# A change to a kernel

A Trainium2 kernel in raw Bass. Each change is traced through the code before it is run; then its result is given, and at the end why.

## The kernel

This version passes the check below. Parts that the changes do not touch are left out, as marked.

~~~python
import concourse.bass as bass
import concourse.mybir as mybir
from concourse.alu_op_type import AluOpType as ALU
from contextlib import ExitStack
def gnn_kernel(nc, x, src, dst, edge_attr, edge_type, rel_weight, w1, b1, w2, b2, out):
    fp32, i32 = mybir.dt.float32, mybir.dt.int32
    ACT = mybir.ActivationFunctionType
    X = mybir.AxisListType.X
    ENG = mybir.EngineType
    P = 128
    N, D = x.shape
    E, F = edge_attr.shape
    R = rel_weight.shape[0]
    T = 8
    GE = T * P
    G = -(-E // GE)
    LAST = E - GE
    DUP = GE * (G - 1) - LAST
    SKIP = DUP // P
    HG = G // 2
    U = 8
    V = 4
    B = 4
    NIT = G // U
# ... lines 25 to 28 left out
    NP = G // 2
    T2 = T // 2
    Q = 2 * T2
    CP, CI = 120, 4
    CN = CP * CI
    NC = NIT - 1
    LP, LI = 125, 4
    LN0 = NC * CN
    NCOL = NC * CI + LI
    AC = 4
    NA = NC // AC + 2
    KA = D + 1
    ACCN = N + P
    BP = 125
    NT = E // P
    AHEAD = U
    EG = 6
    NWL = 2 + 4 + T + 4
    GB = G + B
    PG = 2
    NK = NA + EG // PG
    FAR = float(1 << 20)
# ... lines 51 to 57 stand in the diff
        def sb(name, shape, dt):
            return ctx.enter_context(nc.sbuf_tensor(name, shape, dt))
        def sem(name):
            return ctx.enter_context(nc.semaphore(name))
        def dram(name, shape, dt):
            return nc.dram_tensor(name, shape, dt, kind="Internal").ap()
        h_table = dram("h_table", (N, D), fp32)
        p_table = dram("p_table", (N, D), fp32)
        q_table = dram("q_table", (N + P, D), fp32)
        SROWS = P * (-(-(N + P) // P))
        sums0 = dram("sums0", (SROWS, KA), fp32)
        sums1 = dram("sums1", (SROWS, KA), fp32)
        acc = sb("acc", [P, ACCN], fp32)
        xs = sb("xs", [P, NCOL, D], fp32)
        src_tab = sb("src_tab", [P, G, T], i32)
        key0 = sb("key0", [P, G + 1, T], fp32)
        key1 = sb("key1", [P, GB, T], fp32)
        key_w = sb("key_w", [P, GB], fp32)
        head_rel = sb("head_rel", [HG, 2, T], fp32)
        head_f = sb("head_f", [HG, 2, P], fp32)
        base_row = sb("base_row", [1, G], i32)
        heads_i = sb("heads_i", [Q, NP, 2], i32)
        heads_f = sb("heads_f", [Q, NP, 2], fp32)
        key_p = sb("key_p", [P, NP, 2], fp32)
        place = sb("place", [P, 2, 2 * W1], fp32)
        nodes_t = sb("nodes_t", [P, 2 * D], fp32)
        spread = sb("spread", [Q, P], fp32)
        spread_first = sb("spread_first", [Q, P], fp32)
# ... lines 86 to 91 stand in the diff
        relus = sb("relus", [P, 2, T, KA], fp32)
        q_blk = sb("q_blk", [P, 2, T * D], fp32)
        z_blk = sb("z_blk", [P, T * D], fp32)
        z_slot = sb("z_slot", [P, U, KA], fp32)
        blocks = sb("blocks", [P, T], fp32)
        one_row = sb("one_row", [1, P], fp32)
        b1_row = sb("b1_row", [1, 2, 2, D], fp32)
        attr = sb("attr", [P, U, T * F], fp32)
        attr_t = sb("attr_t", [2 * T * F, U // 2, P], fp32)
        q_win = sb("q_win", [P, V, D], fp32)
        stage = sb("stage", [P, LP * LI], fp32)
        xc = sb("xc", [P, LI, D], fp32)
        sq = sb("sq", [P, LI, D], fp32)
        h = sb("h", [P, LI, D], fp32)
        h_t = sb("h_t", [P, LI // 2, LP], fp32)
        pq_out = sb("pq_out", [P, 2, LI, D], fp32)
        stat = sb("stat", [P, 4, LI], fp32)
        stat_a = sb("stat_a", [P, NK, 4, AC * CI], fp32)
        first_src = sb("first_src", [EG * T, P], i32)
        first_f = sb("first_f", [EG * T, P], fp32)
        ident = sb("ident", [P, P], fp32)
        iota_i = sb("iota_i", [P, C0], i32)
# ... lines 114 to 182 left out
        chunk_nodes, last_nodes = Nodes(CP, CI, 7, 7), Nodes(LP, LI, 0, 1)
# ... lines 184 to 192 left out
        src_float = sem("src_float")
        offsets_made = sem("offsets_made")
        keys_made = sem("keys_made")
        bad_made = sem("bad_made")
        bad_summed = sem("bad_summed")
        flag_made = sem("flag_made")
        prep_turned = sem("prep_turned")
        prep_copied = sem("prep_copied")
        centered_a = sem("centered_a")
        squared_a = sem("squared_a")
        var_made_a = sem("var_made_a")
        std_made_a = sem("std_made_a")
        rstd_made_a = sem("rstd_made_a")
        first_in = sem("first_in")
        first_float = sem("first_float")
        first_turned = sem("first_turned")
        first_idx = sem("first_idx")
        zero_made = sem("zero_made")
        acc_cleared = sem("acc_cleared")
        h_made_a = sem("h_made_a")
        h_stored = [sem(f"h_stored_{b}") for b in range(XR)]
# ... lines 214 to 222 stand in the diff
        heads_in = sem("heads_in")
        heads_float = sem("heads_float")
        key_turned = sem("key_turned")
        key_copied = sem("key_copied")
        typed = sem("typed")
        nodes_copied = sem("nodes_copied")
        place_made = sem("place_made")
        placed = sem("placed")
        window_added = sem("window_added")
        layer0_summed = sem("layer0_summed")
        staged = sem("staged")
        turned = sem("turned")
        x_added = sem("x_added")
        x_added_sum = sem("x_added_sum")
        rstd_made = sem("rstd_made")
        centered = sem("centered")
        squared = sem("squared")
        var_made = sem("var_made")
        std_made = sem("std_made")
        h_made = sem("h_made")
        h_turned = sem("h_turned")
# ... lines 244 to 248 left out
        q_in = [sem(f"q_in_{u}") for u in range(V)]
# ... lines 250 to 263 left out
        pre_added = sem("pre_added")
# ... lines 265 to 272 left out
        sc = {(k, n): sem(f"scattered{n}_{k}") for n in range(2)
              for k in ("consts", "cleared", "zeroed", "ids", "gathered", "dst_float", "turned", "turn_copied", "made",
                        "masked", "summed", "placed", "added", "back_in", "back_turned", "back_copied", "chain")}
        waited = {e: sem(f"waited_{n}") for e, n in ((ENG.SP, "sync"), (ENG.Pool, "gpsimd"), (ENG.DVE, "vector"), (ENG.PE, "tensor"))}
        block = ctx.enter_context(nc.Block())
        class Chain:
            def __init__(self, eng, s, wait=None):
                self.eng, self.s, self.at, self.n = eng, s, 0, 0
                self.wait = wait or (lambda eng, s, value: eng.wait_ge(s, value))
            def __call__(self, ins):
                self.n += 1
                ins.then_inc(self.s, 1)
                self.wait(self.eng, self.s, self.at + self.n)
            def enter(self, i, k):
                self.before = self.at + self.n
                self.at, self.n, self.k = self.before + i * k, 0, k
            def leave(self, turns):
                assert self.n == self.k, (self.n, self.k)
                self.at, self.n = self.before + turns * self.k, 0
        def group_rows(v):
            spans = ((0, HG * GE), (HG * GE, (HG + EVEN) * GE), ((HG + EVEN) * GE, (G - 1) * GE), (LAST, E))
            return [v[a:b].rearrange("(g e) -> g e", e=GE) for a, b in spans]
        def back(it, u, n):
# ... lines 296 to 303 stand in the diff
        def node_rows(v, c):
            if isinstance(c, int) and c == NC:
                return v[LN0:N, :].rearrange("(p i) d -> p i d", i=LI)
            return v[0:LN0, :].rearrange("(c p i) d -> c p i d", p=CP, i=CI)[bass.ds(c, 1)].rearrange("c p i d -> p (c i) d")
        def piece(k):
            if k == NA - 1:
                return LP, slice(NC * CI, NCOL), lambda v: node_rows(v, NC)
            first, end = k * AC, min((k + 1) * AC, NC)
            rows_of = lambda v: v[first * CN:end * CN, :].rearrange("(c p i) d -> p c i d", p=CP, i=CI)
            return CP, slice(first * CI, end * CI), rows_of
        def normed(k):
            if k >= NA:
                v = rows[:, (k - NA) * PG:(k - NA + 1) * PG].rearrange("p u t d -> p (u t) d")
                return P, PG * T, v, v, sq_first
            p, cols, _ = piece(k)
            n = cols.stop - cols.start
            return p, n, xs[0:p, cols, :], xc_a[k % XR][0:p, 0:n, :], sq_a[k % 2][0:p, 0:n, :]
        def by_chunk(v, k):
            return v if k == NA - 1 else v.rearrange("p (c i) d -> p c i d", i=CI)
        def all_chunks(eng, chunk):
            with eng.Fori(0, NC) as c:
                chunk(c, chunk_nodes)
        def scattered_loads(sp, n):
# ... lines 327 to 329 left out
            def tile(t, first):
                for v, to in ((src, s_src), (dst, s_dst), (edge_type, s_typ)):
                    sp.dma_start(to, v[bass.ds(first, P)].rearrange("(p a) -> p a", a=1)).then_inc(sc["ids", n], 16)
                sp.dma_start(s_attr[:, 0:F], edge_attr[bass.ds(first, P), :]).then_inc(sc["ids", n], 16)
# ... lines 334 to 336 left out
            with sp.Fori(1, NT) as t:
# ... lines 338 to 342 left out
            with sp.Fori(0, N // BP) as i:
                wait_apart(sp, sc["back_turned", n], i + 1)
                sp.dma_start(s_back[0:BP, :], sums[bass.ds(i * BP, BP), :]).then_inc(sc["back_in", n], 16)
        def scattered_gathers(pool, n):
# ... lines 347 to 356 left out
            def tile(t):
                wait_apart(pool, sc["ids", n], 64 * (t + 1))
                pool.indirect_dma_start(rows[:, 0, 0, :], None, (h_table, p_table)[n],
                                        bass.IndirectOffsetOnAxis(ap=s_src, axis=0)).then_inc(sc["gathered", n], 16)
                if n == 1:
                    pool.indirect_dma_start(s_q, None, q_table,
                                            bass.IndirectOffsetOnAxis(ap=s_dst, axis=0)).then_inc(sc["gathered", n], 16)
                wait_apart(pool, sc["placed", n], t + 1)
                pool.indirect_dma_start(sums, bass.IndirectOffsetOnAxis(ap=s_out_i, axis=0), s_comb, None,
                                        compute_op=ALU.add).then_inc(sc["added", n], 16)
            with pool.Fori(0, NT) as t:
                tile(t)
            tile(NT)
        def scattered_copies(act, n):
# ... lines 371 to 376 left out
            with act.Fori(0, NT) as t:
                tile(t)
            tile(NT)
        def scattered_products(pe, n):
# ... lines 381 to 398 left out
            with pe.Fori(0, NT) as t:
                tile(t)
            tile(NT)
            pe.sem_inc(sc["back_turned", n], 1)
            with pe.Fori(0, N // BP) as i:
# ... lines 404 to 406 left out
        def scattered_sums(dve, n):
            chain = Chain(dve, sc["chain", n])
            chain(dve.memset(acc[:], 0.0))
            dve.sem_inc(sc["cleared", n], 1)
            dve.wait_ge(sc["consts", n], 6)
            chain(dve.tensor_copy(s_spare, s_spare_i))
            def tile(t, valid):
                dve.wait_ge(sc["ids", n], 64 * (t + 1))
                chain(dve.tensor_copy(s_dstf, s_dst))
                dve.sem_inc(sc["dst_float", n], 1)
# ... lines 417 to 440 left out
            with dve.Fori(0, NT) as t:
# ... lines 442 to 445 left out
            dve.sem_inc(sc["back_copied", n], 1)
            with dve.Fori(0, N // BP) as i:
                dve.wait_ge(sc["back_turned", n], i + 2)
                dve.tensor_copy(acc[0:KA, bass.ds(i * BP, BP)], ps[0:KA, 5, 0:BP]).then_inc(sc["back_copied", n], 1)
            dve.wait_ge(sc["back_copied", n], N // BP + 1)
        @block.sync
        def _(sp):
# ... lines 453 to 469 left out
                n = part.shape[0]
                sp.dma_start(base_row[0:1, g:g + n], part.rearrange("(a g) e -> a g e", a=1)[:, :, 0],
                             allow_slow_non_contiguous=True).then_inc(base_in, 16)
                g += n
            of_pairs = dst[0:(NP - 1) * 2 * GE].rearrange("(m q h e) -> q m h e", q=Q, h=2, e=P)[:, :, :, 0]
            for h in range(2):
                sp.dma_start(heads_i[:, 0:NP - 1, h], of_pairs[:, :, h], allow_slow_non_contiguous=True).then_inc(heads_in, 16)
            for b, first in ((0, (G - 2) * GE), (1, LAST)):
                sp.dma_start(heads_i[b * T2:(b + 1) * T2, NP - 1, :], dst[first:first + GE].rearrange("(q h e) -> q h e", h=2, e=P)[:, :, 0],
                             allow_slow_non_contiguous=True).then_inc(heads_in, 16)
            for k in range(NA):
                p, cols, rows_of = piece(k)
                sp.wait_ge(h_made_a, k + 1)
                sp.dma_start(rows_of(h_table), by_chunk(xc_a[k % XR][0:p, 0:cols.stop - cols.start, :], k)).then_inc(h_stored[k % XR], 16)
            sp.wait_ge(consts_made, 6)
            sp.dma_start(q_table[N:N + P, :], zrows[:]).then_inc(q_stored, 16)
            sp.sem_inc(p_stored, 16)
            def store_pq(c, nodes):
                wait_apart(sp, pq_copied, c + 2)
                for a, (table, stored) in enumerate(((p_table, p_stored), (q_table[0:N, :], q_stored))):
# ... lines 490 to 527 stand in the diff
                    sp.wait_ge(rows_in[u], 16 * T)
                scattered_loads(sp, 0)
                all_chunks(sp, store_pq)
            store_pq(NC, last_nodes)
            def store_out(c, nodes):
                wait_apart(sp, out_added, c + 2)
                cols = slice(NC * CI, NCOL) if nodes is last_nodes else bass.ds(c * CI, CI)
                sp.dma_start(node_rows(out, c), xs[0:nodes.p, cols, :]).then_inc(out_stored, 16)
            sp.wait_ge(base_in, IDS)
            sp.wait_ge(q_stored, 16 * (NC + 2))
            with sp.If(fits > 0):
                def attr_of(edges):
                    return edge_attr[edges, :].rearrange("(g t p) f -> p (g t) f", p=P, t=T)
                def attr_rows(a, b):
                    return attr[:, a:b, :].rearrange("p u (t f) -> p (u t) f", t=T)
                def load_attr(g, k):
                    sp.dma_start(attr_rows(k * B, (k + 1) * B), attr_of(bass.ds(g * GE, B * GE))).then_inc(attr_in[k], 16)
                def load_last_attr():
                    first, k = (G - B) * GE, U // B - 1
                    sp.dma_start(attr_rows(k * B, U - 1), attr_of(slice(first, first + (B - 1) * GE))).then_inc(tail_in, 16)
                    sp.wait_ge(tail_in, 16)
                    sp.dma_start(attr_rows(U - 1, U), attr_of(slice(LAST, E))).then_inc(attr_in[k], 16)
                def load_idx(g, k):
                    sp.dma_start(idx[:, k * B:(k + 1) * B, :], src_tab[:, bass.ds(g, B), :]).then_inc(batch_in[k], 16)
                def load_q(g, v):
                    _, bases = nc.values_load_multi_w_load_instructions(
                        base_row[0:1, bass.ds(g, 2)], engines=[ENG.SP], min_val=0, max_val=N - 1,
# ... lines 555 to 595 stand in the diff
                all_chunks(sp, store_out)
            store_out(NC, last_nodes)
            sp.wait_ge(out_stored, 16 * (NC + 1))
        @block.gpsimd
        def _(pool):
            for v in (ident[:], again[:], spread[:], spread_first[:]):
                pool.memset(v, 0.0).then_inc(pool_chain, 1)
            pool.memset(blocks[:], 1.0).then_inc(pool_chain, 1)
            pool.wait_ge(pool_chain, 5)
            pool.affine_select(out=blocks[:], in_=blocks[:], compare_op=ALU.is_ge, fill=0.0, base=0,
                               pattern=[[-W0, T]], channel_multiplier=1).then_inc(pool_chain, 1)
            pool.affine_select(out=ident[:], in_=ident[:], compare_op=ALU.not_equal, fill=1.0, base=0,
                               pattern=[[-1, P]], channel_multiplier=1).then_inc(consts_made, 1)
            pool.iota(iota_i[:], pattern=[[1, C0]], base=0, channel_multiplier=0).then_inc(consts_made, 1)
            pool.wait_ge(pool_chain, 6)
            pool.affine_select(out=blocks[:], in_=blocks[:], compare_op=ALU.is_ge, fill=0.0, base=W0 - 1,
                               pattern=[[W0, T]], channel_multiplier=-1).then_inc(consts_made, 1)
            pool.memset(one_row[:], 1.0).then_inc(consts_made, 1)
            pool.memset(zrows[:], 0.0).then_inc(consts_made, 1)
            pool.affine_select(out=again[:], in_=again[:], compare_op=ALU.not_equal, fill=FAR, base=-(HG - 1),
                               pattern=[[0, DUP]], channel_multiplier=1).then_inc(consts_made, 1)
# ... lines 617 to 622 left out
                               pattern=[[-T2, 2], [0, P // 2]], channel_multiplier=1).then_inc(consts_made, 1)
            pool.iota(by_first(slot_row_i[:]), pattern=[[P, 2], [1, P // 2]], base=0, channel_multiplier=0).then_inc(consts_made, 1)
            pool.wait_ge(consts_made, 10)
            def gather(table, u, t, s, of=None):
                at = idx[:, u, t:t + 1] if of is None else src_tab[:, of, t:t + 1]
                pool.indirect_dma_start(rows[:, u, t, :], None, table,
                                        bass.IndirectOffsetOnAxis(ap=at, axis=0)).then_inc(s, 16)
            pool.wait_ge(first_idx, 1)
            for u in range(EG):
                for t in range(T):
                    gather(x, u, t, rows_in[u])
            pool.wait_ge(flag_made, 1)
            fits = pool.value_load(flag[0:1, 0:1], min_val=0, max_val=1)
            for b in range(XR):
                pool.wait_ge(h_stored[b], 16 * len(range(b, NA, XR)))
            with pool.If(fits > 0):
                pool.wait_ge(prep_copied, 4)
                for u in range(EG, U):
                    for t in range(T):
                        gather(h_table, u, t, rows_in[u], of=u)
                for u in range(U):
# ... lines 644 to 660 stand in the diff
            with pool.Else():
# ... lines 662 to 673 stand in the diff
                            wait_apart(pool, batch_in[u // B], 16 * (it + NIT - 1))
# ... lines 675 to 682 stand in the diff
                pool.wait_ge(p_stored, 16 * (NC + 2))
                pool.wait_ge(q_stored, 16 * (NC + 2))
                scattered_gathers(pool, 1)
        @block.scalar
        def _(act):
            act.sem_inc(relu_made, AHEAD)
            act.sem_inc(pq_copied, 1)
            act.wait_ge(blocks_cleared, 2)
            loads = [(w_types[h * D:(h + 1) * D, :, h * D:(h + 1) * D], rel_weight.rearrange("r k m -> k r m")) for h in range(2)]
            loads += [(w1ab[half * D:(half + 1) * D, half, a * D:(a + 1) * D], w1[a * D:(a + 1) * D, :])
                      for half in range(2) for a in range(2)]
            loads += [(w_attr[j * F:(j + 1) * F, j, :], w1[2 * D:2 * D + F, :]) for j in range(T)]
            loads += [(b1_row[:, i, 1, :], b1.rearrange("(a m) -> a m", a=1)) for i in range(2)]
            loads += [(w2b[0:D, :], w2), (w2b[D:KA, :], b2.rearrange("(a m) -> a m", a=1))]
            assert len(loads) == NWL
            def load_weights(k):
                for to, v in loads[k * NWL // (NA - 1):(k + 1) * NWL // (NA - 1)]:
                    act.dma_start(to, v).then_inc(weights_in, 16)
            def copy_table(n):
                table, a, half = (src_tab, key0, key1)[n // 4], n // 2 % 2, n % 2
                act.wait_ge(prep_turned, n + 1)
                act.copy(table[:, a * HG:(a + 1) * HG, half * 4:half * 4 + 4].rearrange("p g t -> p t g"),
                         ps[:, n % 4, 0:4 * HG].rearrange("p (t g) -> p t g", g=HG)).then_inc(prep_copied, 1)
            def norm(k, first, end):
                if k < end:
                    p, n, _, xcv, sqv = normed(k)
# ... lines 709 to 735 left out
            act.copy(key_w[:, 0:G], ps[:, 0, 0:G]).then_inc(prep_copied, 1)
# ... lines 737 to 740 left out
            def stage_sums(c, nodes):
                act.wait_ge(turned, c + 1)
                act.copy(stage[0:D, 0:nodes.p * nodes.n],
                         acc[0:D, (slice(LN0, N) if nodes is last_nodes else bass.ds(c * CN, CN))]).then_inc(staged, 1)
# ... lines 745 to 773 left out
            with act.If(fits > 0):
                def group(it, u):
                    g = it * U + u
                    m = it * (U // 2) + u // 2
                    if u % 2 == 0:
                        act.wait_ge(typed, AHEAD + m - 1)
                    for half in range(2):
                        act.wait_ge(slots_summed, 2 * AHEAD + 2 * g + half + 1)
# ... lines 782 to 784 left out
                def copy_nodes(m):
                    act.wait_ge(typed, AHEAD + m + 1)
# ... lines 787 to 793 left out
                def turn_of_groups(it, last=False):
                    for u in range(U):
                        group(it, u)
                        if u % 2 == 0:
                            copy_nodes(it * (U // 2) + u // 2 - 1)
                        if u == 4:
                            act.wait_ge(window_added, AHEAD + it * U + DONE)
                            stage_sums(it - 1, chunk_nodes)
                        if u == 5:
                            square_rows(it - 1, chunk_nodes)
                        if u == 6:
                            take_root(it - 1, chunk_nodes)
                        if u == 7 and not last:
                            copy_ht(it - 1, chunk_nodes)
                            copy_pq(it - 1, chunk_nodes)
                with act.Fori(1, NIT - 1) as it:
                    turn_of_groups(it)
                turn_of_groups(NIT - 1, last=True)
                copy_nodes(NP - 1)
                copy_ht(NC - 1, chunk_nodes)
# ... lines 814 to 816 left out
                copy_pq(NC - 1, chunk_nodes)
# ... lines 818 to 824 left out
            def chunk_out(c, nodes):
                act.wait_ge(out_made, c + 1)
                act.copy(stage[0:KA, 0:nodes.p * nodes.n],
                         acc[0:KA, (slice(LN0, N) if nodes is last_nodes else bass.ds(c * CN, CN))]).then_inc(out_staged, 1)
            with act.If(fits > 0):
                def copy_attr(it, u):
                    act.wait_ge(group_turned, AHEAD + it * (U // 2) + u // 2 + 1)
# ... lines 832 to 835 left out
                def copy_relu(it, u):
                    act.wait_ge(pre_added, AHEAD + it * U + u + 1)
                    act.activation(relu_rows[:, u % 2, :], presum[:, u % 2, 0:T * D], ACT.Relu).then_inc(relu_made, 1)
                def step(it, u, first=False):
                    if not first or u >= 1:
                        copy_relu(*back(it, u, 1))
# ... lines 842 to 852 left out
                with act.Fori(1, NIT) as it:
                    for u in range(U):
                        step(it, u)
                        if u == 5:
                            act.wait_ge(z_added, AHEAD + it * U + DONE)
                            chunk_out(it - 1, chunk_nodes)
                copy_relu(NIT - 1, U - 1)
# ... lines 860 to 866 left out
        def _(dve):
# ... lines 868 to 875 left out
            dve.sem_inc(blocks_cleared, 1)
            dve.memset(key0[:, G, :], FAR)
            dve.memset(key1[:, G:GB, :], FAR)
            dve.memset(key_w[:, G:GB], FAR)
            dve.memset(relus[:, :, :, D:KA], 1.0)
            dve.sem_inc(out_added, 1)
# ... lines 882 to 886 left out
            def check_edges():
# ... lines 888 to 906 left out
                dve.sem_inc(bad_made, 1)
            def norm(k, first, end):
                if k < end:
                    p, n, xv, xcv, _ = normed(k)
                    if k < NA:
                        dve.wait_ge(x_in[k], 16)
                    else:
                        for u in range((k - NA) * PG, (k - NA + 1) * PG):
                            dve.wait_ge(rows_in[u], 16 * T)
# ... lines 916 to 920 left out
                if first < k <= end:
                    p, n, _, _, sqv = normed(k - 1)
                    dve.wait_ge(squared_a, k)
                    dve.tensor_reduce(stat_a[0:p, k - 1, 1, 0:n], sqv, X, ALU.add).then_inc(var_made_a, 1)
                if k > first + 1:
                    p, n, _, xcv, _ = normed(k - 2)
# ... lines 927 to 960 left out
            def make_onehot0(g, b):
                dve.wait_ge(slots_summed, 2 * AHEAD + 2 * g - 2)
                dve.tensor_tensor(onehot[:, b], key0[:, bass.ds(g, 1), :].rearrange("p a (t c) -> p (a t) c", c=1).broadcast_to([P, T, C0]),
# ... lines 964 to 972 left out
            def add_sums(c, nodes):
                p, n = nodes.p, nodes.n
                xv = xs[0:p, (slice(NC * CI, NCOL) if nodes is last_nodes else bass.ds(c * CI, CI)), :]
# ... lines 976 to 1000 left out
            with dve.If(fits > 0):
                dve.sem_inc(window_added, AHEAD)
# ... lines 1003 to 1007 left out
                def add_windows(m):
                    _, bases = nc.values_load_multi_w_load_instructions(
                        base_row[0:1, bass.ds(2 * m, 2)], engines=[ENG.DVE], min_val=0, max_val=N - 1,
                        skip_runtime_bounds_check_because="dst holds nodes' numbers")
                    dve.wait_ge(placed, m + 1)
                    for b in range(2):
                        window = acc[0:D, bass.ds(bases[b], W1)]
                        if b == 1:
                            dve.wait_ge(window_added, AHEAD + 2 * m + 1)
                        dve.tensor_tensor(window, window, win_ps[:, b * W1:(b + 1) * W1], ALU.add).then_inc(window_added, 1)
                def make_place(m):
                    dve.tensor_tensor(place[:], key_p[:, bass.ds(m, 1), :].rearrange("p a (h c) -> p (a h) c", c=1).broadcast_to([P, 2, 2 * W1]),
                                      iota_ps.rearrange("p (a c) -> p a c", a=1).broadcast_to([P, 2, 2 * W1]), ALU.is_equal).then_inc(place_made, 1)
                def step(it, u, first=False):
                    k = it * U + u
                    if not first or u >= 1:
                        make_onehot0(k + 1, (u + 1) % 2)
                        if not first and u in (5, 6, 7):
                            (add_sums, sum_squares, make_h)[u - 5](it - 1, chunk_nodes)
# ... lines 1027 to 1034 left out
                with dve.Fori(1, NIT) as it:
# ... lines 1036 to 1038 left out
                dve.wait_ge(window_added, AHEAD + G)
                dve.sem_inc(layer0_summed, 1)
            with dve.Else():
                dve.wait_ge(acc_cleared, 4)
                scattered_sums(dve, 0)
                dve.sem_inc(layer0_summed, 1)
                all_chunks(dve, chunk_pq)
            chunk_pq(NC, last_nodes)
            def chunk_out(c, nodes):
                xv = xs[0:nodes.p, (slice(NC * CI, NCOL) if nodes is last_nodes else bass.ds(c * CI, CI)), :]
# ... lines 1049 to 1051 left out
            with dve.If(fits > 0):
                dve.sem_inc(pre_added, AHEAD)
                def make_onehots(m, k):
                    dve.tensor_tensor(oh1[:, k * B:(k + 1) * B, :].rearrange("p u (t w) -> p (u t) w", w=W0),
                                      key1[:, bass.ds(m * B, B), :].rearrange("p u (t w) -> p (u t) w", w=1).broadcast_to([P, B * T, W0]),
                                      iota_f[:, 0:W0].rearrange("p (a w) -> p a w", a=1).broadcast_to([P, B * T, W0]), ALU.is_equal).then_inc(onehot1, 1)
                def make_placers(m, k):
                    dve.tensor_tensor(placer[:, k * B:(k + 1) * B, :],
                                      key_w[:, bass.ds(m * B, B)].rearrange("p (u c) -> p u c", c=1).broadcast_to([P, B, P]),
# ... lines 1061 to 1064 left out
                def add_rows(it, u):
                    dve.wait_ge(pre_made, AHEAD + it * U + u + 1)
                    skipped = (isinstance(it, int) and it == NIT - 1) + 1 if u == U - 1 else 0
                    dve.wait_ge(rows_in[u], 16 * T * (NIT + it + 1) - 16 * SKIP * skipped)
                    dve.tensor_tensor(presum[:, u % 2, 0:T * D], pre_ps[:, u % 2, :], rows[:, u].rearrange("p t d -> p (t d)"), ALU.add).then_inc(pre_added, 1)
                by_tile = lambda v: v.rearrange("p (t d) -> p t d", d=D)
                own_tile = blocks[:].rearrange("p (t a) -> p t a", a=1).broadcast_to([P, T, D])
                def mask_z(it, u):
                    dve.wait_ge(z_made, AHEAD + it * U + u + 1)
# ... lines 1074 to 1077 left out
                def add_window(it, u):
                    g = it * U + u
                    _, (base,) = nc.values_load_multi_w_load_instructions(
                        base_row[0:1, bass.ds(g, 1)], engines=[ENG.DVE], min_val=0, max_val=N - 1,
                        skip_runtime_bounds_check_because="dst holds nodes' numbers")
                    window = acc[0:KA, bass.ds(base, W1N)]
# ... lines 1084 to 1089 left out
                def step(it, u, first=False):
                    if not first or u >= 1:
                        add_rows(*back(it, u, 1))
                    if first and u == 1:
                        count_edges(1, 0)
                    if not first or u >= 2:
                        mask_z(*back(it, u, 2))
                    if not first or u >= 3:
                        add_window(*back(it, u, 3))
                    if not first or u >= 2:
                        reduce_z(*back(it, u, 2))
# ... lines 1101 to 1108 left out
                    if not first and u == 7:
                        chunk_out(it - 1, chunk_nodes)
# ... lines 1111 to 1113 left out
                dve.memset(acc[:], 0.0).then_inc(z_added, AHEAD)
                for u in range(U):
                    step(0, u, first=True)
                with dve.Fori(1, NIT) as it:
                    for u in range(U):
                        step(it, u)
                add_rows(NIT - 1, U - 1)
                mask_z(NIT - 1, U - 2)
                add_window(NIT - 1, U - 3)
                reduce_z(NIT - 1, U - 2)
                wait_apart(dve, z_slotted, G - 1)
                mask_z(NIT - 1, U - 1)
                add_window(NIT - 1, U - 2)
                reduce_z(NIT - 1, U - 1)
                add_window(NIT - 1, U - 1)
                dve.wait_ge(z_added, AHEAD + G)
                dve.sem_inc(layer1_summed, 1)
            with dve.Else():
                scattered_sums(dve, 1)
                dve.sem_inc(layer1_summed, 1)
# ... lines 1134 to 1136 left out
        def _(pe):
            for s, n in ((slots_summed, 2 * AHEAD), (typed, AHEAD), (pre_made, AHEAD), (z_made, AHEAD), (group_turned, AHEAD),
                         (turned, 1), (h_turned, 1), (pq_made, 1), (out_made, 1)):
                pe.sem_inc(s, n)
# ... lines 1141 to 1163 left out
            def turn_sums(c, nodes):
                pe.wait_ge(staged, c + 1)
                if nodes is chunk_nodes:
# ... lines 1167 to 1198 left out
            with pe.If(fits > 0):
# ... lines 1200 to 1203 left out
                def sum_slots(g, it, u, first):
# ... lines 1205 to 1210 left out
                    pe.wait_ge(rows_in[u], 16 * T * (it + 1) - (16 * SKIP if isinstance(g, int) and g == G - 1 else 0))
                    for t in range(T):
                        last = pe.matmul(slot_ps[t % 2 * D:(t % 2 + 1) * D, b, t // 2, :], rows[:, u, t, :], onehot[:, b, t, :], start=True, stop=True)
                        if t % 4 == 3:
                            last.then_inc(slots_summed, 1)
# ... lines 1216 to 1237 left out
                def turn_of_groups(it, last=False):
                    for u in range(U):
                        step(it, u)
                        if u == 4:
                            turn_sums(it - 1, chunk_nodes)
                        if u == 7 and not last:
                            turn_h(it - 1, chunk_nodes)
                            multiply_h(it - 1, chunk_nodes)
                with pe.Fori(1, NIT - 1) as it:
                    turn_of_groups(it)
                turn_of_groups(NIT - 1, last=True)
                apply_types(NP - 1, (NP - 1) % 2)
                turn_h(NC - 1, chunk_nodes)
                place_nodes(NP - 1)
                turn_sums(NC, last_nodes)
                multiply_h(NC - 1, chunk_nodes)
# ... lines 1254 to 1265 left out
            with pe.If(fits > 0):
# ... lines 1267 to 1276 left out
                def pick_q(it, u):
                    if u % B == 0:
                        wait_apart(pe, onehots_copied, it * 4 + u // B * 2 + 2)
                    pe.wait_ge(q_in[u % V], 16 * (it * (U // V) + u // V + 1))
                    pe.matmul(q_ps, placer_t[:, u, :], q_win[:, u % V, :], start=True, stop=True).then_inc(q_picked, 1)
# ... lines 1282 to 1286 left out
                def sum_group(it, u):
                    pe.wait_ge(relu_made, AHEAD + it * U + u + 1)
# ... lines 1289 to 1292 left out
                def step(it, u, first=False):
                    if not first or u >= 1:
                        products(*back(it, u, 1))
                    if not first or u >= 3:
                        place_z(*back(it, u, 3))
                    if not first or u >= 2:
                        sum_group(*back(it, u, 2))
# ... lines 1300 to 1319 left out
                with pe.Fori(1, NIT) as it:
                    for u in range(U):
                        step(it, u)
                        if u == 6:
                            chunk_out(it - 1, chunk_nodes)
                products(NIT - 1, U - 1)
                place_z(NIT - 1, U - 3)
                sum_group(NIT - 1, U - 2)
                wait_apart(pe, z_masked, G - 1)
                sum_group(NIT - 1, U - 1)
                place_z(NIT - 1, U - 2)
                place_z(NIT - 1, U - 1)
# ... lines 1332 to 1352 left out
~~~

## The check

Each version is built for the chip and then run in the instruction-level simulator with its race detector on. The run must end, and the outputs must be finite and agree with the reference within bounds. A version can fail by a data race, a semaphore race, a deadlock, NaN or inf, wrong values, a read of memory that it has not written, or a refusal by the build. The simulator fills memory that was never written with NaN and refuses most reads of bytes that still belong to an earlier tile.

## Change 1, to the kernel above

~~~diff
--- before.py
+++ after.py
@@ -51,7 +51,6 @@
     DONE = 2
     EVEN = (HG - 1) // 16 * 16
     IDS = 16 * 4
-    PACE = (16, 8)
     assert PG * T == AC * CI and U - EG == PG and EG < U and G % U == 0 and G % 2 == 0 and LN0 + LP * LI == N and 0 < DUP and NC % AC == 1 and U == 8
     ctx = ExitStack()
     with ctx:
@@ -86,6 +85,7 @@
         slot_row_i = sb("slot_row_i", [1, P], i32)
         slot_row = sb("slot_row", [1, P], fp32)
         idx = sb("idx", [P, U, T], i32)
+        spacer = sb("spacer", [P, T * D], fp32)
         rows = sb("rows", [P, U, T, D], fp32)
         onehot = sb("onehot", [P, 2, T, C0], fp32)
         slots = sb("slots", [P, 2, R, P], fp32)
@@ -214,9 +214,7 @@
         blocks_cleared = sem("blocks_cleared")
         batch_in = [sem(f"batch_in_{k}") for k in range(U // B)]
         rows_in = [sem(f"rows_in_{u}") for u in range(U)]
-        asked = sem("asked")
-        granted = sem("granted")
-        paced = [sem(f"paced_{b}") for b in range(2)]
+        spaced = sem("spaced")
         onehot0 = sem("onehot0")
         slots_summed = sem("slots_summed")
         slots_copied = sem("slots_copied")
@@ -296,8 +294,6 @@
             return (it if u >= n else it - 1), (u - n) % U
         def on(it, u, n):
             return (it if u + n < U else it + 1), (u + n) % U
-        def asks(it, u, second):
-            return (NIT - 2 if second else -2) * U + it * U + u + (0 if second else 1)
         def wait_apart(eng, s, value):
             eng.wait_ge(s, value)
             eng.sem_inc(waited[eng.engine], 1)
@@ -490,38 +486,26 @@
                     if a == 1 and nodes is last_nodes:
                         sp.wait_ge(pq_copied, c + 3)
                     sp.dma_start(node_rows(table, c), pq_out[0:nodes.p, a, 0:nodes.n, :]).then_inc(stored, 16)
+            def wait_landed(k, turns, skips=False):
+                for u in range(k * B, (k + 1) * B):
+                    wait_apart(sp, rows_in[u], 16 * T * turns - (16 * SKIP if skips and u == U - 1 else 0))
             sp.wait_ge(flag_made, 1)
             fits = sp.value_load(flag[0:1, 0:1], min_val=0, max_val=1)
             with sp.If(fits > 0):
                 def batch(it, k):
                     g = it * U + k * B
-                    wait_apart(sp, slots_summed, 2 * (g + B))
+                    wait_landed(k, it)
                     sp.dma_start(idx[:, k * B:(k + 1) * B, :], src_tab[:, bass.ds(g, B), :]).then_inc(batch_in[k], 16)
                 sp.wait_ge(prep_copied, 4)
                 sp.wait_ge(weights_in, 16 * NWL)
                 sp.dma_start(w_attr[T * F:2 * T * F], w_attr[0:T * F]).then_inc(weights_copied, 16)
-                def first_batch(k):
-                    sp.wait_ge(slots_summed, 2 * (AHEAD + G - U + (k + 1) * B))
+                with sp.Fori(2, NIT) as it:
+                    for k in range(U // B):
+                        batch(it, k)
+                    store_pq(it - 2, chunk_nodes)
+                for k in range(U // B):
+                    wait_landed(k, NIT, skips=True)
                     sp.dma_start(idx[:, k * B:(k + 1) * B, :], src_tab[:, k * B:(k + 1) * B, :]).then_inc(batch_in[k], 16)
-                def turn_of_loads(it, last=False):
-                    for u in range(U):
-                        wait_apart(sp, asked, asks(it, u, False))
-                        for _ in range(PACE[0]):
-                            sp.sem_inc(paced[u % 2], 1)
-                        sp.sem_inc(granted, 1)
-                        if u == 1:
-                            batch(it, 1)
-                        if u == 4:
-                            store_pq(it - 2, chunk_nodes)
-                        if u == 5 and not last:
-                            batch(it + 1, 0)
-                        if u == 5 and last:
-                            first_batch(0)
-                batch(2, 0)
-                with sp.Fori(2, NIT - 1) as it:
-                    turn_of_loads(it)
-                turn_of_loads(NIT - 1, last=True)
-                first_batch(1)
                 store_pq(NC - 1, chunk_nodes)
             with sp.Else():
                 for u in range(EG):
@@ -555,41 +539,31 @@
                         skip_runtime_bounds_check_because="dst holds nodes' numbers")
                     for b in range(2):
                         sp.dma_start(q_win[:, v + b, :], q_table[bass.ds(bases[b], P), :]).then_inc(q_in[v + b], 16)
-                def loads_after(it, u, ahead=2):
-                    g = it * U + u
-                    if ahead or u < V:
-                        wait_apart(sp, pre_added, AHEAD + g + 1)
-                        load_q(g + V - 1, (u + V - 1) % V)
-                    if u % B == B - 1 and (ahead or u < B):
-                        k = u // B
-                        if ahead:
+                def pairs(it, ahead=2):
+                    for u in range(1, U, 2):
+                        g, k = it * U + u, u // B
+                        if u % B == B - 1 and ahead:
+                            wait_landed(k, NIT + it + 1, skips=True)
                             load_idx((it + 1) * U + k * B, k)
-                        if ahead == 1 and k == U // B - 1:
-                            load_last_attr()
-                        else:
-                            load_attr((it + 1) * U + k * B if ahead else 0, k)
-                def turn_of_pairs(it, ahead=2, first=False, store=True):
-                    for u in range(U):
-                        if not first or u >= 1:
-                            wait_apart(sp, asked, asks(it, u, True))
-                            for _ in range(PACE[1]):
-                                sp.sem_inc(paced[u % 2], 1)
-                            sp.sem_inc(granted, 1)
-                        if u % 2 == 1 and (not first or u >= 3):
-                            before, v = back(it, u, 2)
-                            loads_after(before, v, ahead if u >= 3 else min(ahead + 1, 2))
-                        if u == 1 and store:
-                            store_out(it - 2, chunk_nodes)
+                        if ahead or u < V:
+                            wait_apart(sp, pre_added, AHEAD + g + 1)
+                            load_q(g + V - 1, (u + V - 1) % V)
+                        if u % B == B - 1 and (ahead or u < B):
+                            if ahead == 1 and k == U // B - 1:
+                                load_last_attr()
+                            else:
+                                load_attr((it + 1) * U + k * B if ahead else 0, k)
                 for k in range(U // B):
                     load_attr(k * B, k)
                 for v in range(0, V, 2):
                     load_q(v, v)
-                turn_of_pairs(0, first=True, store=False)
-                turn_of_pairs(1, store=False)
-                with sp.Fori(2, NIT - 2) as it:
-                    turn_of_pairs(it)
-                turn_of_pairs(NIT - 2, ahead=1)
-                turn_of_pairs(NIT - 1, ahead=0)
+                pairs(0)
+                with sp.Fori(1, NIT - 2) as it:
+                    pairs(it)
+                    store_out(it - 1, chunk_nodes)
+                pairs(NIT - 2, ahead=1)
+                store_out(NIT - 3, chunk_nodes)
+                pairs(NIT - 1, ahead=0)
                 store_out(NC - 1, chunk_nodes)
             with sp.Else():
                 scattered_loads(sp, 1)
@@ -644,17 +618,16 @@
                     pool.wait_ge(slots_summed, 2 * (AHEAD + u + 1))
                     for t in range(T):
                         gather(h_table, u, t, rows_in[u], of=U + u)
-                pool.sem_inc(asked, 1)
+                pool.sem_inc(spaced, 1)
                 def turn_of_rows(it, last=False):
                     for u in range(U):
-                        wait_apart(pool, granted, asks(it, u, False))
-                        if not last or u < U - 1:
-                            pool.sem_inc(asked, 1)
+                        wait_apart(pool, spaced, (it - 2) * U + u + 1)
                         if u % B == 0:
                             wait_apart(pool, batch_in[u // B], 16 * (it - 1))
                         wait_apart(pool, slots_summed, 2 * AHEAD + 2 * (it * U + u - 2))
                         for t in range(SKIP if last and u == U - 1 else 0, T):
                             gather(h_table, u, t, rows_in[u])
+                        pool.memset(spacer[:], 0.0).then_inc(spaced, 1)
                 with pool.Fori(2, NIT - 1) as it:
                     turn_of_rows(it)
                 turn_of_rows(NIT - 1, last=True)
@@ -662,12 +635,9 @@
                 pool.wait_ge(h_made_a, NK)
                 scattered_gathers(pool, 0)
             with pool.If(fits > 0):
-                def turn_of_groups(it, first=False, last=False):
+                def turn_of_groups(it, last=False):
                     for u in range(U):
-                        if not first or u >= 1:
-                            wait_apart(pool, granted, asks(it, u, True))
-                        if not last or u < U - 1:
-                            pool.sem_inc(asked, 1)
+                        wait_apart(pool, spaced, (NIT - 2 + it) * U + u + 1)
                         if u == 0:
                             wait_apart(pool, p_stored, 16 * (NC + 2))
                         if u % B == 0:
@@ -675,8 +645,8 @@
                         wait_apart(pool, pre_added, it * U + u + AHEAD - 2)
                         for j in range(SKIP if last and u == U - 1 else 0, T):
                             gather(p_table, u, j, rows_in[u])
-                turn_of_groups(0, first=True)
-                with pool.Fori(1, NIT - 1) as it:
+                        pool.memset(spacer[:], 0.0).then_inc(spaced, 1)
+                with pool.Fori(0, NIT - 1) as it:
                     turn_of_groups(it)
                 turn_of_groups(NIT - 1, last=True)
             with pool.Else():
~~~

### Trace

1. Hunks in diff order.
- `PACE` goes; `spacer` [P, T*D] fp32 is added to SBUF.
- Semaphores `asked`, `granted`, `paced[2]` go; `spaced` comes. The helper `asks` goes.
- SP, layer 0: new `wait_landed` on `rows_in`; `batch` waits on that instead of `slots_summed`; `turn_of_loads` and `first_batch` become a loop over 2..NIT-1 plus a tail.
- SP, layer 1: `loads_after` and `turn_of_pairs` become `pairs`; `store_out` calls move.
- Pool, layer 0: waits on `granted` become waits on `spaced`; a memset of `spacer` ends each group.
- Pool, layer 1: likewise, and turn 0 joins the Fori.

2. New operand and names. `pool.memset(spacer[:], 0.0)` writes SBUF, which GpSimd may do; nothing reads `spacer`, so unwritten bytes do not matter. `t % 2 * D:(t % 2 + 1) * D` on PSUM partitions gives D at most 64, so the growth is at most 8*64*4 = 2048 bytes per partition. The full total cannot be formed because several widths are in left-out lines. Semaphores fall by three. No printed line still names a removed semaphore or helper.

3. Does `spaced` count right? `pool.sem_inc(spaced, 1)` sets 1. Turn 2, u=0 waits (2-2)*8+0+1 = 1; its memset makes 2; u=1 waits 2. At it=3, u=0 the wait is 9: 1 plus 8 memsets. The last group of layer 0, it=NIT-1, u=7, waits (NIT-3)*8+8 = 8(NIT-2), and leaves 8(NIT-2)+1. Layer 1, it=0, u=0 waits (NIT-2)*8+1, equal. Its last wait is one less than its final value. Each wait is exactly the completion of the previous memset.

4. Can two spacer memsets overlap? The Trainium skill's GPSIMD page warns that consecutive Pool instructions are no barrier between the cores and that a semaphore wait is needed. Every memset after the first stands behind a wait for the previous one's increment, across the layer boundary too. The write-after-write is ordered.

5. Is `idx` overwritten while a gather reads it? `batch(it, k)` calls `wait_landed(k, it)`: `rows_in[u] >= 128*it` for the four u of the batch. Turn 0 and turn 1 each add T*16 = 128, so at it=2 the value is 256. This covers the x gathers, which read `idx` for u<EG. At it=3, 384 means turn 2's gathers landed. The DMA page says the full increment means the data has landed, and then the gather has also used its indices. Intermediate counts cannot alias: turn `it` cannot gather for that u until `batch_in[k]` reaches 16*(it-1), issued only after this wait. Ordered.

6. Tail and the SKIP count. Turn NIT-1, u=7 issues T-SKIP gathers. `wait_landed(k, NIT, skips=True)` subtracts 16*SKIP only at u=7, giving 128*NIT - 16*SKIP. Batches 2..NIT-1 give `batch_in` 16*(NIT-2); the tail load makes 16*(NIT-1), which layer 1 turn 0 asks (`16 * (it + NIT - 1)`). The counts agree.

7. Does layer 0 lock up? SP issues batch(it,0), batch(it,1), then `store_pq(it-2)`, which waits `pq_copied >= it`. The initial 1 plus chunks 0..it-2 give it, if each `copy_pq` adds one; its body is left out. ACT calls `copy_pq(it-2)` in turn it-1 at u=7, after PE's `multiply_h(it-2)` there. If PE looks one group ahead into turn it, the indices for that turn are already requested. ACT's next `copy_pq(it-1)`, in turn it, may need this store, but the store depends on nothing of turn it's end. Batch(it+1,0) needs turn it's rows, and Pool's gate `2 * AHEAD + 2 * (it * U + u - 2)` needs only earlier sums. Chunks stored: 0..NIT-3 in the loop, then NC-1 = NIT-2, then NC. No cycle and no chunk missed.

8. Were removed grants the only guard on `rows`? In layer 0 the gather for g still waits until g-2 groups are summed, so g-8 has been read. In layer 1 `pre_added` at g+AHEAD-2 covers g-8 likewise. For layer 1 turn 0, `p_stored >= 16*(NC+2)` at u=0 follows all layer 0 stores to `p_table`. The printed gates carry the hazard without `granted`.

9. Layer 1 loads. pairs(0): u=1 waits for group 1 and loads q 4,5 into slots 0,1; u=3 loads 6,7 into 2,3; u=5 loads 8,9; u=7 loads 10,11. The first two `load_q` give 0..3. A middle turn it=5, u=3 has g=43: rows of u=0..3 at 128*(NIT+6), idx for group 48, then `pre_added` AHEAD+44, q 46,47 into slots 2,3, attr for 48. At NIT-1, ahead=0 leaves u=1 and u=3, so q ends with the last group; attr at u=3 reloads group 0, as the old `loads_after` did. NIT-2 with k=1 uses `load_last_attr`. The old two-step delay only moved these loads later; their `pre_added` value is unchanged.

10. Does the earlier `load_idx` race, now ahead of the `pre_added` wait? Its own wait proves all four slots' gathers landed: for u=7, 128*(NIT+it+1) - 16*SKIP, one shortened turn so far, matching `add_rows`. Pool then still waits `pre_added` before incrementing `rows_in[u]` again, so DVE's wait on it is past. `batch_in` is also safe: landed rows mean Pool passed the previous value. That question closes.

11. Does `wait_landed` at u=7 hang? Pool's gather at u=7 needs group 8it+4 added; its q came at u=1 and its attr in the previous turn. The following `pre_added` wait for 8it+7 already implies those rows, so no stronger dependence appears.

12. `store_out(it-1)` after pairs(it) needs `out_added >= it+1`. DVE adds chunk it-1 at step(it,7), before `add_rows(it,7)`, which pairs(it) has awaited. Chunks: 0..NIT-4, NIT-3, NIT-2, then NC. Complete.

13. No fault follows from printed lines. The riskiest new access is SP's idx reload behind gathers in flight; `wait_apart(sp, rows_in[u], 16 * T * turns ...)` closes it. What is left is the unsummed SBUF total and left-out bodies. The forecast is a pass.

Verdict before the run: it passes the check (chance of passing: 87 in 100).

### Result

The version passed the check.

## Why change 1 passed

A near version failed with a semaphore race:

~~~text
SemaphoreRace: Pool (I-2065) waits for semaphore $155 begun >= 3, which can be met by SP (I-143) (incremented it to 2), SP (I-162) (incremented it to 3) and also by SP (I-143) (incremented it to 2), Pool (I-2049) (incremented it to 4): on hardware the wait may pass after either.
~~~

From that version to this one (the hunks that bear on the fault; 6 others are left out):

~~~diff
--- before.py
+++ after.py
@@ -217,8 +215,5 @@
         batch_in = [sem(f"batch_in_{k}") for k in range(U // B)]
         rows_in = [sem(f"rows_in_{u}") for u in range(U)]
-        asked = sem("asked")
-        begun = sem("begun")
-        drawn = sem("drawn")
-        paced = [sem(f"paced_{b}") for b in range(2)]
+        spaced = sem("spaced")
         onehot0 = sem("onehot0")
         slots_summed = sem("slots_summed")
@@ -300,9 +295,4 @@
         def on(it, u, n):
             return (it if u + n < U else it + 1), (u + n) % U
-        def begins(it, u, second):
-            j = (NIT - 2 if second else -2) * U + it * U + u
-            return 2 * j + (0 if second else 1)
-        def asks(it, u, second):
-            return (NIT - 2 if second else -2) * U + it * U + u + (0 if second else 1)
         def wait_apart(eng, s, value):
             eng.wait_ge(s, value)
@@ -502,31 +495,16 @@
                 def batch(it, k):
                     g = it * U + k * B
-                    wait_apart(sp, slots_summed, 2 * (g + B))
+                    wait_landed(k, it)
                     sp.dma_start(idx[:, k * B:(k + 1) * B, :], src_tab[:, bass.ds(g, B), :]).then_inc(batch_in[k], 16)
                 sp.wait_ge(prep_copied, 4)
                 sp.wait_ge(weights_in, 16 * NWL)
                 sp.dma_start(w_attr[T * F:2 * T * F], w_attr[0:T * F]).then_inc(weights_copied, 16)
-                def first_batch(k):
-                    sp.wait_ge(slots_summed, 2 * (AHEAD + G - U + (k + 1) * B))
+                with sp.Fori(2, NIT) as it:
+                    for k in range(U // B):
+                        batch(it, k)
+                    store_pq(it - 2, chunk_nodes)
+                for k in range(U // B):
+                    wait_landed(k, NIT, skips=True)
                     sp.dma_start(idx[:, k * B:(k + 1) * B, :], src_tab[:, k * B:(k + 1) * B, :]).then_inc(batch_in[k], 16)
-                def turn_of_loads(it, last=False):
-                    for u in range(U):
-                        wait_apart(sp, asked, asks(it, u, False))
-                        for _ in range(PACE[0]):
-                            sp.sem_inc(paced[u % 2], 1)
-                        sp.sem_inc(begun, 1)
-                        if u == 1:
-                            batch(it, 1)
-                        if u == 4:
-                            store_pq(it - 2, chunk_nodes)
-                        if u == 5 and not last:
-                            batch(it + 1, 0)
-                        if u == 5 and last:
-                            first_batch(0)
-                batch(2, 0)
-                with sp.Fori(2, NIT - 1) as it:
-                    turn_of_loads(it)
-                turn_of_loads(NIT - 1, last=True)
-                first_batch(1)
                 store_pq(NC - 1, chunk_nodes)
             with sp.Else():
@@ -651,13 +619,8 @@
                     for t in range(T):
                         gather(h_table, u, t, rows_in[u], of=U + u)
-                pool.sem_inc(asked, 1)
-                pool.sem_inc(begun, 1)
+                pool.sem_inc(spaced, 1)
                 def turn_of_rows(it, last=False):
                     for u in range(U):
-                        wait_apart(pool, begun, begins(it, u, False))
-                        for _ in range(LATER):
-                            pool.sem_inc(drawn, 1)
-                        if not last or u < U - 1:
-                            pool.sem_inc(asked, 1)
+                        wait_apart(pool, spaced, (it - 2) * U + u + 1)
                         if u % B == 0:
                             wait_apart(pool, batch_in[u // B], 16 * (it - 1))
@@ -665,5 +628,5 @@
                         for t in range(SKIP if last and u == U - 1 else 0, T):
                             gather(h_table, u, t, rows_in[u])
-                        pool.memset(spacer[:, bass.ds((it - 2) * U + u, 1)], 0.0).then_inc(begun, 1)
+                        pool.memset(spacer[:], 0.0).then_inc(spaced, 1)
                 with pool.Fori(2, NIT - 1) as it:
                     turn_of_rows(it)
~~~

The easiest place to break was the counter that paces Pool's gathers. `wait_apart(pool, spaced, (it - 2) * U + u + 1)` holds because only Pool raises `spaced`: `pool.sem_inc(spaced, 1)` once, then `pool.memset(spacer[:], 0.0).then_inc(spaced, 1)` per group. Turn 2 waits 1 at u=0 and 2 at u=1; layer 1 starts at (NIT-2)*8+1, the value layer 0 left. Each value has one incrementer, and each wait asks for the whole total so far, so one set of increments can meet it.

The near version counted two engines in `begun`. `begins(2, 1, False)` is 3. Pool's `sem_inc(begun, 1)` gives 1. SP's first `sp.sem_inc(begun, 1)` gives 2. The third may be SP's second, since Pool raises `asked` to 2 before its gathers, or the memset's `.then_inc(begun, 1)`. The message says so: I-143 and I-162 reach 3, or I-143 with Pool's I-2049, which came to 4 in that run. I-2049 is likely the u=0 memset and I-2065 the u=1 wait. The rule, that different increments must not be able to meet one wait, comes from the message.

Another moved access, SP's `idx` reload, rests on `wait_landed`, which asks the full `rows_in` count of each slot.

On a chip. No chip run of this version is shown, and a pass in the simulator leaves that open.

The trace in hindsight. The forecast was right. Step 3 decided it, by matching every `spaced` wait after the first to the previous memset; step 4 used that to order the writes of `spacer`. It shows Pool as the only incrementer in its count without stating that as the point. Recounted: the final `spaced` value is 8(2*NIT-2)+1 and the last wait 8(2*NIT-2); step 9's group 43, q 46 and 47 and attr 48 hold, as does step 12's `out_added >= it+1`. One sentence is loose: step 3 ends with each wait being the completion of the previous memset, but the first wait, for 1, is met by `pool.sem_inc(spaced, 1)`, as the step's own first sentence shows. Step 7 rested on the left-out body of `copy_pq`, and step 2 left the SBUF total unsummed; the pass settles both for the build and the simulator. Step 13 put the most risk on the `idx` reload; the near run failed at the pacing counter.

To carry over. When a change paces one engine by a counter, list every instruction that increments it and check that each wait's value can be reached by one set of increments only. A counter that two engines raise can reach the value before the awaited instruction has counted.
